# A change to a kernel

A Trainium2 kernel in raw Bass. Each change is traced through the code before it is run; then its result is given, and at the end why.

## The inputs

From the reference program:

~~~python
kernel_name = 'mk_adj_ffn_d2_adj_r2_7a8c9c'
~~~

The reference program's inputs, by name, type and shape:

~~~text
x: float32 [2048, 128]
adj: int32 [2048, 2048]
L0_gnn_W: float32 [128, 128]
L0_gnn_b: float32 [128]
L0_gnn_a: float32 [4, 64]
L0_ffn_Wg: float32 [8, 128]
L0_ffn_bg: float32 [8]
L0_ffn_W1: float32 [8, 512, 128]
L0_ffn_b1: float32 [8, 512]
L0_ffn_W2: float32 [8, 128, 512]
L0_ffn_b2: float32 [8, 128]
L1_gnn_W: float32 [128, 128]
L1_gnn_a: float32 [64, 1]
L1_ffn_route_id: int32 [64]
L1_ffn_Wi: float32 [256, 128]
L1_ffn_bi: float32 [256]
L1_ffn_Wr: float32 [2, 16, 256, 256]
L1_ffn_br: float32 [2, 16, 256]
L1_ffn_Ws: float32 [2, 1, 256, 256]
L1_ffn_bs: float32 [2, 1, 256]
L1_ffn_Wo: float32 [128, 256]
L1_ffn_bo: float32 [128]
~~~

## The kernel

This version passes the check below. Parts that the changes do not touch are left out, as marked.

~~~python
from contextlib import ExitStack
import numpy as np
import concourse.bass as bass
from concourse import mybir
ALU = mybir.AluOpType
ACT = mybir.ActivationFunctionType
F32 = mybir.dt.float32
BF16 = mybir.dt.bfloat16
I32 = mybir.dt.int32
AX_X = mybir.AxisListType.X
RMAX = bass.bass_isa.ReduceOp.max
P = 128
N = 2048
T = N // P
CT = 4
C = T // CT
CW = CT * P
H = 4
# ... lines 19 to 22 left out
QT = 4
Q = T // QT
E0 = 8
HC = 4
# ... lines 27 to 45 left out
    def event(self, name, by=1):
# ... lines 47 to 55 left out
def gnn_moe_stack(nc, a, out):
    with ExitStack() as ctx:
        def sb(name, shape, dt=F32):
            return ctx.enter_context(nc.sbuf_tensor(name, shape, dt))
        def sem(name):
            return ctx.enter_context(nc.semaphore(name))
        maskT = sb("maskT", [P, T, N], BF16)
        x = sb("x", [P, T, P])
        hT = sb("hT", [P, N])
        hTc = sb("hTc", [P, CW])
# ... lines 66 to 68 left out
        sbc = heads[:, 0:H * CW].rearrange("p (h i) -> p h i", h=H)
        v1 = heads[:, :].rearrange("p (t v) -> p t v", t=T)
        att = sb("att", [P, CT * 2 * VW])
        ysb = sb("ysb", [P, 3, CW])
# ... lines 73 to 76 left out
        ind = arena[:, 0:8192].bitcast(BF16).rearrange("p (q b j i) -> p q b j i", q=Q, b=2, j=QT)
        uf = maskT[:, :, N - 4 * H * V1:N].bitcast(F32).rearrange("p t (h b v) -> p t h b v", h=H, b=2)
        whx0 = arena[:, 8192:8192 + T * XC].rearrange("p (t k) -> p t k", t=T)
        w1 = arena[:, 8192:10240].rearrange("p (s e f) -> p s e f", s=2, e=2)
        w2 = arena[:, 10240:12288].rearrange("p (s e c d) -> p s e c d", s=2, e=2, c=HC)
        whx1 = arena[:, 0:3 * CT * XM].rearrange("p (s t k) -> p s t k", s=3, t=CT)
        wide = arena[:, 2048:2048 + 4 * WW].rearrange("p (s i) -> p s i", s=4)
        kept = maskT[:, :, 0:2 * KC * HID].bitcast(F32)
        thirds = maskT[:, :, 2 * KC * HID:2 * WW // 2].bitcast(F32)
        w_arena = arena[:, 4096:8192].rearrange("p (s k n) -> p s k n", s=2 * GT, k=KC)
        def w_second(t, g):
# ... lines 88 to 93 stand in the diff
        def in_arena(parts, *dims):
            n = int(np.prod(dims))
# ... lines 96 to 109 left out
        u6 = u.rearrange("p (h t b) s v -> p t h b s v", t=T, h=H)
        u2 = reg_b[:, :].bitcast(BF16).rearrange("p (g w) -> p g w", w=2 * VW)
# ... lines 112 to 118 stand in the diff
        wxs = [sb(f"wx{s}", [P, XM]) for s in range(2)]
        wsq = sb("wsq", [P, 2 * H + 1])
        wnorm = sb("wnorm", [P, 2 * H + 1])
# ... lines 122 to 128 stand in the diff
        bac = sb("bac", [P, 2 * H])
        bsum = sb("bsum", [P, H])
# ... lines 131 to 133 left out
        var = sb("var", [P, T])
        nhalf = sb("nhalf", [P, T])
# ... lines 136 to 142 stand in the diff
        arg = sb("arg", [P, T, H, 2])
        zt = sb("zt", [P, T, H])
# ... lines 145 to 153 left out
        wgT = sb("wgT", [P, E0])
        bg = sb("bg", [P, E0])
        b1 = sb("b1", [P, E0, HC])
        b2 = sb("b2", [E0, P])
        sc = sb("sc", [P, CT, E0])
        sc2 = sb("sc2", [P, CT, E0])
        first_i = sb("first_i", [P, E0], I32)
        first_w = sb("first_w", [P, E0])
        oh = sb("oh", [P, 2, CT, E0])
        key = sb("key", [P, CT, E0])
        gst = sb("gst", [P, 8, CT])
        comb = sb("comb", [P, CT, E0])
        routing = sb("routing", [P, CW])
        whole = routing[:, 0:CT * VW]
        combT = routing[0:E0, :].rearrange("e (t i) -> e t i", t=CT)
        ohx = routing[:, :].bitcast(BF16).rearrange("e (r i) -> e r i", r=2)
        route = sb("route", [1, N // GRP], I32)
        route16 = sb("route16", [P, N // GRP], I32)
        routef = sb("routef", [P, N // GRP])
# ... lines 173 to 175 left out
        onehot = sb("onehot", [P, N // GRP])
        bank = [ctx.enter_context(nc.psum_tensor(f"bank{b}", [P, 512], F32)) for b in range(8)]
        bankb = [t[:, :].bitcast(BF16) for t in bank]
        full = [sem(f"bank{b}_full") for b in range(8)]
# ... lines 180 to 182 left out
        s_x = [sem(f"x_chunk{c}_loaded") for c in range(C)]
        s_w = sem("first_projection_loaded")
# ... lines 185 to 191 stand in the diff
        s_sum = sem("routed_weights_added")
        s_skip = sem("skip_connection_added")
# ... lines 194 to 197 left out
        s_second = [sem(f"second_routed_layer_slot{r}_loaded") for r in range(4)]
        s_const = sem("constants_ready")
# ... lines 200 to 212 left out
        s_u = sem("values_ready")
        s_above = sem("scaled_logits_ready")
        s_g = sem("indicator_above_ready")
        s_ind = sem("indicator_quad_ready")
        s_indf = sem("indicator_quad_used")
# ... lines 218 to 227 left out
        s_probf = sem("probability_quad_used")
        s_wc = sem("shared_weights_summed")
# ... lines 230 to 236 stand in the diff
            ("bound", "weight_norms_ready"), ("score", "later_source_scores_ready"))}
# ... lines 238 to 250 stand in the diff
            return ap.unsqueeze(len(ap.shape)).to_broadcast([*ap.shape, n])
        def split(engine, h, then):
            f = uf[:, :, h, :, :]
            for b in range(2):
                engine.tensor_tensor(uf[:, :, h, b, 0:DH], whx0[:, :, h * DH:(h + 1) * DH],
                                     more(bd[:, :, h, b], DH), ALU.mult)
            then(engine.tensor_copy(uf[:, :, h, :, DH], bd[:, :, h, :]))
            then(engine.tensor_copy(u6[:, :, h, :, 0, :], f))
            then(engine.tensor_tensor(f, f, u6[:, :, h, :, 0, :], ALU.subtract))
            then(engine.tensor_copy(u6[:, :, h, :, 1, :], f))
# ... lines 261 to 266 stand in the diff
            for c in range(C):
                sp.dma_start(x[:, c * CT:(c + 1) * CT, :], xin[:, c * CT:(c + 1) * CT, :]).then_inc(s_x[c], 16)
            sp.wait_ge(s_const, NC)
# ... lines 270 to 276 left out
            sp.dma_start(bg[:, :], a["bg"].to_broadcast([P, E0])).then_inc(s_w2, 16)
            sp.dma_start(b1[:, :, :], a["b1"]).then_inc(s_w2, 16)
# ... lines 279 to 284 stand in the diff
            sp.wait_ge(s_u, H)
# ... lines 286 to 303 stand in the diff
                        sp.wait_ge(ev["y"], c * (E0 + 1) + (2 if h == 2 else 5))
                    load_pair(c, h, c < C - 1 or h < 2)
                    if c == C - 1 and h == 1:
                        for r in range(2):
                            sp.wait_ge(ev["score"], 2 + r)
                            sp.dma_start(rows_l1[:, bass.ts(r, CW)],
                                         hTc[r * GRP:r * GRP + H, :]).then_inc(s_spill, 16)
                        sp.wait_ge(s_spill, 16 * (C + 1))
                        for g in range(H):
                            sp.wait_ge(full[1], C * H - 1 if g < H - 1 else C * H)
                            sp.dma_start(rows1[:, g, 0:2 * CW],
                                         rows_l1[g:g + 1, :].to_broadcast([P, 2 * CW])).then_inc(s_row[g], 16)
                    if c == 1:
                        for n in range(h * L * QT, (h + 1) * L * QT):
# ... lines 318 to 341 left out
            sp.wait_ge(full[3], BANK3)
            load_second(0)
            load_second(1)
            for t in range(4, T):
                sp.wait_ge(full[3 + t % 2 * 2], (BANK5 if t % 2 else BANK3) + (t - 4) // 2 * (L + 1) + L)
                load_second(t)
        @block.gpsimd
        def _(pool):
            nc.gpsimd.memset(ident[:, :], 0.0).then_inc(s_pool, 1)
            for m in (asel[0], asel[1]):
                nc.gpsimd.memset(m[:, :], 0.0).then_inc(s_const, 1)
            nc.gpsimd.memset(ones[:, :], 1.0).then_inc(s_const, 1)
            for i, v in enumerate((SHIFT, SLOPE * SHIFT, -SHIFT, -SLOPE * SHIFT)):
                last = nc.gpsimd.memset(consts[:, i:i + 1], v)
            last.then_inc(s_const, 1)
            nc.gpsimd.iota(first_i[:, :], pattern=[[-1, E0]], base=E0, channel_multiplier=0).then_inc(s_pool, 1)
            nc.gpsimd.iota(chan_i[:, :], pattern=[[0, 1]], base=0, channel_multiplier=1).then_inc(s_pool, 1)
            pool.wait_ge(s_pool, 3)
            nc.gpsimd.affine_select(out=ident[:, :], in_=ident[:, :], compare_op=ALU.not_equal, fill=1.0,
                                    base=0, pattern=[[-1, P]], channel_multiplier=1).then_inc(s_pool, 1)
# ... lines 362 to 376 stand in the diff
                nc.gpsimd.tensor_tensor(xi, xi, brow.unsqueeze(1).to_broadcast([P, CT, P]),
# ... lines 378 to 385 stand in the diff
                pool.wait_ge(s_split, k.event("split"))
            pool.wait_ge(ev["score"], 1)
            nc.gpsimd.memset(hT[:, 0:2 * L * HID], 0.0).then_inc(s_clear, 1)
            def widen_bias(g):
                then(nc.gpsimd.tensor_copy(bpart, brs))
                then(nc.gpsimd.tensor_scalar(bpart, bpart, above_g[:, g - 1:g], None, ALU.mult))
                then(nc.gpsimd.tensor_tensor(brs, brs, bpart, ALU.add))
# ... lines 393 to 398 stand in the diff
                nc.gpsimd.tensor_tensor(xi, xi, ysb[:, e % 3, :].rearrange("p (t d) -> p t d", d=P),
                                        ALU.add).then_inc(s_acc, 1)
                if c == 0 and e == 1:
                    pool.wait_ge(s_br, 16 * 2 * PARTS)
                    then(nc.gpsimd.tensor_tensor(brs, brs, bsr, ALU.add))
                    for g in range(1, P // GRP):
                        then(nc.gpsimd.tensor_scalar(above_g[:, g - 1:g], chan[:, 0:1], float(g * GRP), -1.0,
                                                     ALU.is_ge, ALU.mult))
# ... lines 407 to 410 left out
                if c == 0 and e == PARTS + 2:
                    then(nc.gpsimd.tensor_scalar(above_g[:, :], above_g[:, :], float(GRP), None, ALU.mult))
# ... lines 413 to 419 left out
                if c == 2 and e in (1, 2, 3, 4):
# ... lines 421 to 423 left out
                    pool.dma_start(routed[:, l, :, o:o + P], ident[:, :].unsqueeze(1).to_broadcast([P, E1, P]),
# ... lines 425 to 435 left out
            def select(t):
                pool.wait_ge(full[3], BANK3 + (t - 2) // 2 * (L + 1) + 1)
# ... lines 438 to 464 left out
        def _(pe):
            k = Count()
            mm = nc.tensor.matmul
            def use(b, event):
                if b in k.bank:
                    name, v = k.freed(b)
                    pe.wait_ge(ev[name], v)
                k.fill(b, event)
            def ln_transpose(b=6, src=xn):
                pe.wait_ge(s_xn, k.event("xn"))
                use(b, "hTc")
                for i in range(CT):
                    last = nc.tensor.transpose(bank[b][:, i * P:(i + 1) * P], src[:, i, :], ident[:, :])
# ... lines 478 to 493 stand in the diff
                    b = banks[i // 2]
                    if i % 2 == 0:
                        use(b, "proj")
# ... lines 497 to 499 left out
                    if i % 2:
                        last.then_inc(full[b], 1)
            def source_row(h, c):
                b = 6 + h % 2
                use(b, "rows")
                mm(bank[b][:, :], wrep[:, h, :], hT[:, bass.ts(c, CW)], start=True,
                   stop=True).then_inc(full[b], 1)
            def attend(h):
                use(0, "att")
                use(1, "att")
                for q in range(Q):
                    pe.wait_ge(s_ind, k.event("ind"))
                    for j in range(QT):
                        t = q * QT + j
                        for i in range(CT):
# ... lines 515 to 520 left out
                            if t == T - 1 and i % 2:
                                last.then_inc(full[i // 2], 1)
                    if q < Q - 1:
                        last.then_inc(s_indf, 1)
            def attend_whole(h):
                pe.wait_ge(s_u, h + 1)
                use(2, "att")
# ... lines 528 to 532 left out
                last.then_inc(full[2], 1)
            def attend_first(h):
                use(0, "att")
                use(1, "att")
                for q in range(Q):
                    pe.wait_ge(s_ind, k.event("ind"))
                    for j in range(QT):
                        t = q * QT + j
                        for i in range(CT):
# ... lines 542 to 545 left out
                            if t == T - 1 and i % 2:
                                last.then_inc(full[i // 2], 1)
                    if q < Q - 1:
                        last.then_inc(s_indf, 1)
            def scores(src=xn):
# ... lines 551 to 556 left out
                last.then_inc(full[4], 1)
            def combine_weights():
# ... lines 559 to 562 left out
                last.then_inc(full[6], 1)
            def combine(b=5):
# ... lines 565 to 568 left out
                last.then_inc(full[b], 1)
            def first_layer(pair):
                s = pair % 2
                pe.wait_ge(s_wp[s], k.event(f"pair{s}", 32))
                for e in (2 * pair, 2 * pair + 1):
                    for c in range(HC):
                        b = HB[c]
                        use(b, "hid")
                        mm(bank[b][:, :], w1[:, s, e % 2, c * P:(c + 1) * P], hTc[:, :], start=True,
                           stop=True).then_inc(full[b], 1)
            def second_layer(pair):
                s = pair % 2
                for e in (2 * pair, 2 * pair + 1):
                    b = 4 + e % 2
                    use(b, "y")
                    pe.wait_ge(ev["hid"], k.at("hid") - (HC if e % 2 == 0 else 0))
                    for i in range(CT):
                        for c in range(HC):
                            last = mm(bank[b][:, i * P:(i + 1) * P], hid[:, e % 2, c, i * P:(i + 1) * P],
                                      w2[:, s, e % 2, c, :], start=(c == 0), stop=(c == HC - 1))
                    last.then_inc(full[b], 1)
                    if e == 0:
                        combine_weights()
            pe.wait_ge(s_const, NC)
            pe.wait_ge(s_w, 16 * NW)
            pe.wait_ge(s_brep, 1)
            use(6, "ext")
            mm(bank[6][:, 0:8], wnat[0], asel[0][:, :], start=True, stop=True)
            mm(bank[6][:, 8:16], wnat[1], asel[1][:, :], start=True, stop=True)
            mm(bank[6][:, 16:24], brep, asel[0][:, :], start=True, stop=True).then_inc(full[6], 1)
            ln_transpose(6, xn)
            pe.wait_ge(ev["ext"], 1)
# ... lines 601 to 605 left out
            for h in range(H):
                source_row(h, 0)
# ... lines 608 to 622 stand in the diff
                    use(4, "score")
                    for c in range(1, C):
# ... lines 625 to 632 stand in the diff
                for h in range(H):
                    attend(h)
# ... lines 635 to 639 left out
            def row_scores(c, b):
                pe.wait_ge(ev["hTc"], 2 * C + c)
                use(b, "score")
                mm(bank[b][0:H, :], wxs[1][:, P:P + H], hT[:, bass.ts(c, CW)], start=True,
                   stop=True).then_inc(full[b], 1)
# ... lines 645 to 663 left out
            def attend_wide(g):
                if g == 0:
                    for b in range(WT // 3):
                        use(b, "att")
                pe.wait_ge(s_v1, g // 2 + 1)
                for t in (2 * g, 2 * g + 1):
                    pe.wait_ge(s_wide, t + 1)
                    for i in range(WT):
# ... lines 672 to 674 left out
                        if t == T - 1 and i % 3 == 2:
                            last.then_inc(full[b], 1)
                if g < T // 2 - 2:
                    last.then_inc(s_widef, 1)
            def attend1(t):
# ... lines 680 to 683 left out
                for i in range(CT):
# ... lines 685 to 687 left out
                    if t == T - 1 and i >= 2:
                        last.then_inc(full[b], 1)
# ... lines 690 to 694 left out
            def hidden(i):
# ... lines 696 to 700 left out
                last.then_inc(full[b], 1)
# ... lines 702 to 706 left out
            def layer(t, l):
# ... lines 708 to 722 left out
                last.then_inc(full[b], 1)
            def turn(i):
# ... lines 725 to 730 left out
                last.then_inc(full[b], 1)
            def output(i):
# ... lines 733 to 738 left out
                last.then_inc(full[b], 1)
# ... lines 740 to 743 left out
            def first(e):
                if e % 2 == 0:
                    pe.wait_ge(s_wp[e // 2 % 2], k.event(f"pair{e // 2 % 2}", 32))
                for c in range(HC):
                    b = HT[(e * HC + c) % len(HT)]
                    use(b, "hid")
                    mm(bank[b][:, :], w1[:, e // 2 % 2, e % 2, c * P:(c + 1) * P], hTc[:, :], start=True,
                       stop=True).then_inc(full[b], 1)
            def second(e):
                use(4, "y")
                pe.wait_ge(ev["hid"], (C - 1) * E0 * HC + (e + 1) * HC)
# ... lines 755 to 758 left out
                last.then_inc(full[4], 1)
# ... lines 760 to 829 left out
        def _(act):
            k = Count()
            af = nc.scalar.activation
            def got(b):
                act.wait_ge(full[b], k.event(f"full{b}"))
            def ln_out(c=None, b=6):
# ... lines 836 to 847 stand in the diff
                    got(b)
                    n = whx.shape[2]
                    af(whx[:, c * CT + 2 * half:c * CT + 2 * half + 2, :],
                       bank[b][:, 0:2 * XM].rearrange("p (t k) -> p t k", t=2)[:, :, 0:n],
                       ACT.Copy).then_inc(ev["proj"], 1)
            def source_row(h):
                got(6 + h % 2)
                af(sbc[:, h, :], bank[6 + h % 2][:, :], ACT.Copy).then_inc(ev["rows"], 1)
            def source_rows1(c):
                for h in range(H):
                    got(6 + h % 2)
                    af(rows1[:, h, c * CW:(c + 1) * CW] if c < 3 else rows3[h], bank[6 + h % 2][:, :], ACT.Exp,
                       bias=nmx[:, h:h + 1], scale=SLOPE).then_inc(ev["rows"], 1)
            def whole_sums():
# ... lines 862 to 864 left out
                got(2)
                af(whole, bank[2][:, 0:CT * VW], ACT.Copy).then_inc(ev["att"], 1)
            def sums(*widths, to=att):
# ... lines 868 to 871 left out
                for b, w in enumerate(widths):
                    got(b)
                    af(to[:, o:o + w], bank[b][:, 0:w], ACT.Copy).then_inc(ev["att"], 1)
# ... lines 875 to 879 left out
            def scores():
                ln_out()
                got(4)
                af(sc[:, :, :], bank[4][:, 0:CT * E0].rearrange("p (t e) -> p t e", e=E0),
                   ACT.Copy).then_inc(ev["sc"], 1)
            def gate():
                act.wait_ge(s_gap, k.event("gap"))
                af(gst[:, 3, :], gst[:, 2, :], ACT.Exp).then_inc(s_gex, 1)
            def combine_weights():
                got(6)
                af(combT[:, :, :], bank[6][0:E0, :].rearrange("p (t i) -> p t i", i=P),
                   ACT.Copy).then_inc(ev["combT"], 1)
            def combine(b=5):
                y_slot(3)
                got(b)
                af(ysb[:, 2, :], bank[b][:, :], ACT.Copy).then_inc(ev["y"], 1)
# ... lines 896 to 922 left out
            af(bac[:, :], bank[6][:, 16:24], ACT.Copy).then_inc(ev["ext"], 1)
# ... lines 924 to 928 left out
            for h in range(H):
                if h == H - 1:
                    act.wait_ge(s_arg, 1)
                    af(bd[:, :, :, 0], dsh[:, :, :], ACT.Exp, bias=consts[:, 0:1])
                    af(bd[:, :, :, 1], dsh[:, :, :], ACT.Exp, bias=consts[:, 1:2], scale=SLOPE).then_inc(s_exp, 1)
                source_row(h)
            got(6)
            af(wnorm[:, :], bank[6][:, 0:2 * H + 1], ACT.Copy).then_inc(ev["bound"], 1)
            act.wait_ge(s_arg, 2)
            af(ab[:, :, :, 0], arg[:, :, :, 0], ACT.Exp, bias=consts[:, 2:3])
            af(ab[:, :, :, 1], arg[:, :, :, 1], ACT.Exp, bias=consts[:, 3:4]).then_inc(s_exp, 1)
            def above(n, h, q):
                b = (n + 1) % 2 if n < H else 1
                user = n - 2 if n <= H else n - 1
                if user >= 0 and q < Q - 1:
                    act.wait_ge(s_indf, user * (Q - 1) + q + 1)
                elif user >= 0:
                    act.wait_ge(full[1], user + 1)
                if n >= H:
                    act.wait_ge(s_row[h], 16 * (n // H))
                for j in range(QT):
                    last = af(ind[:, q, b, j, :], sbc[:, h, :], ACT.Relu, bias=nd[:, q * QT + j, h:h + 1],
                              scale=BIG)
                last.then_inc(s_above, 1)
            def head(c, h):
                if c and c * H + h + 1 < C * H:
                    above(c * H + h + 1, (h + 1) % H, 1)
# ... lines 956 to 958 left out
                ready = (h,) if c else ((), (0, 1), (2,), (3,))[h]
# ... lines 960 to 989 stand in the diff
                first_layer(0)
                gate()
                for h in range(H):
# ... lines 993 to 995 left out
                    for e in (2 * h, 2 * h + 1):
                        above(c * H + h + 1, (h + 1) % H, 2 + e % 2)
# ... lines 998 to 1000 left out
            def row_scores(c, b):
                act.wait_ge(s_nmx, 1)
                got(b)
                af(hTc[c * GRP:c * GRP + H, :], bank[b][0:H, :], ACT.Exp, bias=nmx_col[c * GRP:c * GRP + H, :],
# ... lines 1005 to 1010 left out
            for h in range(H):
# ... lines 1012 to 1022 left out
                if h < H - 1:
                    above((C - 1) * H + h + 1, h + 1, 2)
                    above((C - 1) * H + h + 1, h + 1, 3)
# ... lines 1026 to 1031 left out
            def exponents(c):
# ... lines 1033 to 1037 left out
                af(v1[:, tiles, P], whx1[:, c % 3, :, XC], ACT.Exp, bias=nmx[:, H:H + 1]).then_inc(s_exp, 1)
# ... lines 1039 to 1044 left out
            def first(e):
                for c in range(HC):
                    b = HT[(e * HC + c) % len(HT)]
                    got(b)
                    af(hid[:, e % 2, c, :], bank[b][:, :], ACT.Relu, bias=b1[:, e, c:c + 1]).then_inc(ev["hid"], 1)
# ... lines 1050 to 1088 left out
            def layer(i):
                b = 3 + i % 2 * 2
                got(b)
                af(hn[:, i % 2, :], bank[b][:, 0:HID], ACT.Relu).then_inc(ev["htt"], 1)
            def turn(i, l):
                b = 2 + i % 2 * 2
                got(b)
                af(htt[:, i % 2, l + 1, :], bank[b][:, 0:HID], ACT.Copy).then_inc(ev["htt"], 1)
            def output(i):
# ... lines 1098 to 1100 left out
                af(ysb[:, 0, i * P:(i + 1) * P], bank[b][:, 0:P], ACT.Copy).then_inc(ev["y"], 1)
# ... lines 1102 to 1131 left out
        def _(dve):
            k = Count()
            v = nc.vector
            def then(ins):
                ins.then_inc(s_dve, 1)
                dve.wait_ge(s_dve, k.event("dve"))
# ... lines 1138 to 1166 left out
            def norm(c, unit, to=xn):
                dve.wait_ge(ev["hTc"], unit)
                then(statistics(c * CT))
                deviations(CT)
                scale(c * CT, to)
            def norms(n, unit):
# ... lines 1173 to 1176 left out
                dve.wait_ge(ev["hTc"], unit)
                for c in range(2):
                    scale(c * CT, (xn, odiv)[(c + n) % 2], c * CT)
            for c in range(C):
                dve.wait_ge(s_x[c], 16)
                last = statistics(c * CT, c * CT)
                if c == 0:
                    dve.wait_ge(s_const, NC)
                    dve.wait_ge(s_bcol, 16)
                    v.tensor_scalar(brep, ones[:, :], bcol[:, 0:1], None, ALU.mult).then_inc(s_brep, 1)
            then(last)
            deviations(T)
            for c in range(C):
                if c >= 2:
                    dve.wait_ge(ev["hTc"], c - 1)
                scale(c * CT, (xn, odiv)[c % 2], c * CT)
            dve.wait_ge(ev["ext"], 1)
            def replicate(s):
                for h in range(H):
                    v.tensor_scalar(wrep[:, h, :], ones[:, :], wxs[s][:, P + h:P + h + 1], None,
                                    ALU.mult).then_inc(s_rep, 1)
# ... lines 1198 to 1200 left out
            then(v.tensor_scalar(wm, wm, 1.0 / H, None, ALU.mult))
            v.tensor_tensor(wsq[:, :], wxs[1][:, P:XM], wxs[1][:, P:XM], ALU.mult).then_inc(s_wsq, 1)
            then(v.tensor_tensor(bsum[:, :], bac[:, 0:H], bac[:, H:2 * H], ALU.add))
# ... lines 1204 to 1226 stand in the diff
                            dve.wait_ge(full[1], n)
                        last = v.tensor_tensor(ind[:, q, 0, :, :], maskT[:, q * QT:(q + 1) * QT, cs],
                                               ind[:, q, 1, :, :], ALU.min)
                    else:
                        if c:
                            dve.wait_ge(s_row[h], 16 * c)
                        else:
                            dve.wait_ge(ev["rows"], n + 1)
                        dve.wait_ge(s_indf, (n - 1) * (Q - 1) + 1)
                        for t in range(QT):
                            last = v.scalar_tensor_tensor(ind[:, 0, 0, t, :], sbc[:, h, :], thr[:, t, h:h + 1],
                                                          maskT[:, t, cs], ALU.is_gt, ALU.mult)
                    last.then_inc(s_g, 1)
                    dve.wait_ge(s_g, (n - H) * Q + (q + 1))
                    v.tensor_tensor(ind[:, q, 1, :, :], maskT[:, q * QT:(q + 1) * QT, cs], ind[:, q, 0, :, :],
                                    ALU.subtract).then_inc(s_ind, 1)
# ... lines 1243 to 1249 stand in the diff
            g0 = gmax[:, :].unsqueeze(1).to_broadcast([P, T, H])
            v.tensor_tensor(dsh[:, :, :], D0, g0, ALU.subtract).then_inc(s_arg, 1)
            then(v.tensor_tensor(gb[:, :], gmax[:, :], bsum[:, :], ALU.add))
            then(v.tensor_tensor(zt[:, :, :], S0, gb[:, :].unsqueeze(1).to_broadcast([P, T, H]), ALU.add))
            then(v.scalar_tensor_tensor(zm[:, :, :], zt[:, :, :], SLOPE, zt[:, :, :], ALU.mult, ALU.max))
            v.tensor_tensor(arg[:, :, :, 0], zt[:, :, :], zm[:, :, :], ALU.subtract)
            v.scalar_tensor_tensor(arg[:, :, :, 1], zt[:, :, :], SLOPE, zm[:, :, :], ALU.mult,
                                   ALU.subtract).then_inc(s_arg, 1)
            dve.wait_ge(s_exp, 1)
# ... lines 1259 to 1265 stand in the diff
                v.tensor_scalar(var[:, 0:H], wnorm[:, 0:H], float(P), None, ALU.mult)
                then(v.tensor_scalar(var[:, H:H + 1], wnorm[:, 2 * H:2 * H + 1], float(P), None, ALU.mult))
                inverse_root(H + 1)
                then(v.tensor_tensor(var[:, 0:H + 1], var[:, 0:H + 1], rstd[:, 0:H + 1], ALU.mult))
                v.tensor_tensor(step[:, 0:H], ident[:, 0:H], ident[:, GRP:GRP + H], ALU.add)
                then(v.tensor_scalar(nmx[:, 0:H], var[:, 0:H], -SLOPE, LIFT, ALU.mult, ALU.add))
                then(v.tensor_tensor(step[:, 0:H], step[:, 0:H], nmx[:, 0:H], ALU.mult))
                v.reduce_sum(nmx_col[:, :], step[:, 0:H], AX_X)
                v.tensor_scalar(nmx[:, H:H + 1], var[:, H:H + 1], -1.0, None, ALU.mult).then_inc(s_nmx, 1)
            def merge(c, h):
# ... lines 1276 to 1285 left out
                then(v.tensor_tensor(wred[:, :, :].rearrange("p (t b) v -> p t b v", b=2),
                                     red[:, :, :].rearrange("p (t b) v -> p t b v", b=2),
                                     more(ab[:, bass.ts(c, CT), h, :], V1), ALU.mult))
# ... lines 1289 to 1291 left out
                then(v.tensor_tensor(odiv[:, :, 0:DH], num[:, :, 0:DH], more(rden[:, 0:CT], DH), ALU.mult))
                xo = x[:, bass.ts(c, CT), h * DH:(h + 1) * DH]
                then(v.tensor_tensor(xo, xo, odiv[:, :, 0:DH], ALU.add))
            def best(c, unit):
                dve.wait_ge(ev["sc"], unit - C + 1)
                dve.wait_ge(s_w2, 16 * NW2)
                fw = first_w[:, :].unsqueeze(1).to_broadcast([P, CT, E0])
                then(v.tensor_tensor(sc[:, :, :], sc[:, :, :], bg[:, :].unsqueeze(1).to_broadcast([P, CT, E0]),
                                     ALU.add))
                src = sc
                for r in range(2):
                    then(v.tensor_reduce(gst[:, r, :], src[:, :, :], AX_X, ALU.max))
                    then(v.tensor_tensor(key[:, :, :], src[:, :, :], more(gst[:, r, :], E0), ALU.is_equal))
                    then(v.tensor_tensor(key[:, :, :], key[:, :, :], fw, ALU.mult))
                    then(v.tensor_reduce(gst[:, 4, :], key[:, :, :], AX_X, ALU.max))
                    then(v.tensor_tensor(oh[:, r, :, :], key[:, :, :], more(gst[:, 4, :], E0), ALU.is_equal))
                    if r == 0:
                        then(v.scalar_tensor_tensor(sc2[:, :, :], oh[:, 0, :, :], NEG, sc[:, :, :], ALU.mult,
# ... lines 1310 to 1312 left out
            def gate(c, unit):
# ... lines 1314 to 1316 left out
                then(v.tensor_tensor(gst[:, 7, :], gst[:, 3, :], gst[:, 6, :], ALU.mult))
                v.tensor_tensor(key[:, :, :], oh[:, 1, :, :], more(gst[:, 7, :], E0), ALU.mult)
                then(v.tensor_tensor(sc2[:, :, :], oh[:, 0, :, :], more(gst[:, 6, :], E0), ALU.mult))
# ... lines 1320 to 1328 left out
                if h == 1:
                    split(v, 3, then)
# ... lines 1331 to 1337 stand in the diff
                gate(c - 1, c - 1 + C)
                if c == 1:
                    score_bounds()
                for h in range(1, H):
                    indicate(c, h)
                    if c == C - 1 and h == H - 1:
                        dve.wait_ge(ev["hTc"], 2 * C + 1)
                    merge(c, h - 1)
                    if c == C - 1 and h == H - 2:
                        dve.wait_ge(s_acc, 2 * (E0 + 1))
                        norms(2, 2 * C - 1)
            replicate(1)
            dve.wait_ge(s_acc, (C - 1) * (E0 + 1))
# ... lines 1351 to 1353 left out
            def products(h, tiles, slots, row, columns, ready):
                before = k.at("step") - len(tiles)
                for j, t in enumerate(tiles):
# ... lines 1357 to 1359 left out
                    last = v.scalar_tensor_tensor(p, row, nd[:, t, h:h + 1], p if h else maskT[:, t, columns],
                                                  ALU.max, ALU.mult)
# ... lines 1362 to 1373 left out
            def last_tiles(first, n):
                if first >= 8:
                    dve.wait_ge(s_probf, first // QT - 1)
# ... lines 1377 to 1388 left out
            dve.wait_ge(ev["rows"], 2 * H)
# ... lines 1390 to 1397 left out
            dve.wait_ge(s_acc, C * (E0 + 1))
# ... lines 1399 to 1402 left out
            dve.wait_ge(ev["rows"], 3 * H)
# ... lines 1404 to 1418 left out
            dve.wait_ge(ev["hTc"], 2 * C + 5)
# ... lines 1420 to 1456 left out
~~~

## The check

Each version is built for the chip and then run in the instruction-level simulator with its race detector on. The run must end, and the outputs must be finite and agree with the reference within bounds. A version can fail by a data race, a semaphore race, a deadlock, NaN or inf, wrong values, a read of memory that it has not written, or a refusal by the build. The simulator fills memory that was never written with NaN and refuses most reads of bytes that still belong to an earlier tile. The race detector takes semaphore waits and drains, with what follows from them, as order. Queue order serves between TensorE's matmuls and transposes, except in the row-tile case below; on another engine it does not order a compute instruction's write after an earlier compute instruction's read, whatever the distance. It also counts as data races, when nothing orders them, two engines on one PSUM bank and 32-partition quadrant, reads included; two matmuls from different row tiles of one tiling mode into one bank and quadrant; and two Pool instructions in which different Q7 cores both read or both write the same 16 partitions, the cores being counted from each operand's start partition. A wait on an engine's compute instruction covers its earlier compute instructions. Most reads of SBUF or PSUM bytes last written under another tensor's name are refused, padding included.

## Change 1, to the kernel above

~~~diff
--- before.py
+++ after.py
@@ -88,6 +88,7 @@
             m = t % 2 * GT + g
             return w_arena[:, m, :, :] if t % 4 < 2 else thirds[:, KC * m:KC * (m + 1), :]
         routed = nc.dram_tensor("routed_sums", (P, L, E1, KC * HID), F32, kind="Internal").ap()
+        mask_rows = nc.dram_tensor("mask_rows", (N, N + P), BF16, kind="Internal").ap()
         later_rows = nc.dram_tensor("source_rows", (C - 1, H, CW), F32, kind="Internal").ap()
         rows_l1 = nc.dram_tensor("second_layer_rows", (H, 2 * CW), F32, kind="Internal").ap()
         at = [8192]
@@ -112,7 +113,6 @@
         rows1 = reg_b[:, :].rearrange("p (h i) -> p h i", h=H)[:, :, 0:WW]
         rows3 = [hT[:, h * CW:(h + 1) * CW] for h in range(H - 1)] + [ysb[:, 1, :]]
         reg_c = sb("reg_c", [P, 4096])
-        adj = reg_c[:, :].bitcast(BF16).rearrange("p (s j) -> p s j", s=4)
         hid = reg_c[:, :].rearrange("p (e c i) -> p e c i", e=2, c=HC)
         w_first = reg_c[:, :].rearrange("p (s k n) -> p s k n", s=2 * GT, k=KC)
         prob = arena[:, 0:4096].rearrange("p (s i) -> p s i", s=8)
@@ -122,7 +122,6 @@
         asel = [sb(f"asel{s}", [P, 2 * H]) for s in range(2)]
         wrep = sb("wrep", [P, H, P])
         ident = sb("ident", [P, P])
-        identb = sb("identb", [P, P], BF16)
         ones = sb("ones", [P, P])
         consts = sb("consts", [P, 4])
         bcol = sb("bcol", [P, 1])
@@ -136,7 +135,7 @@
         step = sb("step", [P, T])
         rstd = sb("rstd", [P, T])
         nd = sb("nd", [P, T, H])
-        thr = sb("thr", [P, 2 * QT, H])
+        thr = sb("thr", [P, QT, H])
         dsh = sb("dsh", [P, T, H])
         bd = sb("bd", [P, T, H, 2])
         ab = sb("ab", [P, T, H, 2])
@@ -185,7 +184,8 @@
         s_w2 = sem("small_weights_loaded")
         s_wp = [sem(f"expert_pair_slot{r}_loaded") for r in range(2)]
         s_w1 = sem("second_mixture_loaded")
-        s_adj = [sem(f"adj_slot{r}_loaded") for r in range(4)]
+        s_cast = [sem(f"mask_rows_mod4_{r}_stored") for r in range(4)]
+        s_mask = [sem(f"mask_rows_mod4_{r}_transposed") for r in range(CT)]
         s_spill = sem("later_source_scores_stored")
         s_row = [sem(f"source_row{h}_loaded") for h in range(H)]
         s_shared = sem("shared_weights_copied")
@@ -230,7 +230,7 @@
         s_ohx = sem("onehot_chunk_ready")
         s_out = sem("output_stored")
         ev = {name: sem(what) for name, what in (
-            ("ext", "score_weights_ready"), ("mask", "mask_half_row_ready"), ("hTc", "chunk_transposed"),
+            ("ext", "score_weights_ready"), ("hTc", "chunk_transposed"),
             ("proj", "projected_half_chunk_ready"), ("rows", "source_row_ready"), ("att", "attention_sums_ready"),
             ("sc", "gate_scores_ready"), ("combT", "combine_weights_transposed"), ("hid", "hidden_block_ready"),
             ("y", "weighted_output_ready"), ("htt", "hidden_tile_ready"),
@@ -238,13 +238,11 @@
         NW = 4 + 2 * H + 1
         NW2 = 6
         NW1 = 4
-        NC = 8
-        ROWS = (range(5, 8), range(8, 11), range(11, 14), range(14, T))
-        MASK_BANKS = ((6, 7), (3, 5))
+        NC = 7
         HB = (2, 3, 6, 7)
         HT = (5, 6, 7)
-        BANK3 = T // 2 + C + (C - 1) * E0 + 1
-        BANK5 = T // 2 + (C - 1) * (E0 // 2 + 1) + len(range(0, E0 * HC, len(HT))) + C
+        BANK3 = C + (C - 1) * E0 + 1
+        BANK5 = (C - 1) * (E0 // 2 + 1) + len(range(0, E0 * HC, len(HT))) + C
         FFN_Y = C * (E0 + 1)
         block = ctx.enter_context(nc.Block())
         def more(ap, n):
@@ -261,6 +259,9 @@
             if h:
                 engine.wait_ge(s_u, h)
             engine.tensor_tensor(u6[:, :, h, :, 2, :], f, u6[:, :, h, :, 1, :], ALU.subtract).then_inc(s_u, 1)
+        def mask_ready(engine, c):
+            for r in range(CT):
+                engine.wait_ge(s_mask[r], 16 * (c + 1))
         @block.sync
         def _(sp):
             xin = a["x"].rearrange("(t p) d -> p t d", p=P)
@@ -279,6 +280,12 @@
             sp.dma_start(b2[:, :], a["b2"]).then_inc(s_w2, 16)
             sp.dma_start(route[:, :], a["route"]).then_inc(s_w2, 16)
             sp.dma_start(route16[:, :], a["route"].to_broadcast([P, N // GRP])).then_inc(s_w2, 16)
+            def transpose_rows(rows):
+                for r in rows:
+                    sp.wait_ge(s_cast[r % 4], 16 * (r // 4 + 1))
+                    sp.dma_start(maskT[:, :, r * P:(r + 1) * P], mask_rows[r * P:(r + 1) * P, 0:N],
+                                 transpose=True).then_inc(s_mask[r % CT], 16)
+            transpose_rows(range(CT + 1))
             sp.wait_ge(ev["score"], 1)
             for c in range(1, C):
                 sp.dma_start(later_rows[c - 1], hTc[(c - 1) * GRP:(c - 1) * GRP + H, :]).then_inc(s_spill, 16)
@@ -286,18 +293,24 @@
             sp.wait_ge(s_arg, 2)
             def load_pair(c, h, wait):
                 if wait:
-                    sp.wait_ge(full[5], T // 2 + c * (H + 1) + (h if h >= 2 else h - 1))
+                    sp.wait_ge(full[5], c * (H + 1) + (h if h >= 2 else h - 1))
                 e = slice(2 * h, 2 * h + 2)
                 sp.dma_start(w1[:, h % 2, :, :], a["w1T"][:, e, :]).then_inc(s_wp[h % 2], 16)
                 sp.dma_start(w2[:, h % 2, :, :, :], a["w2T"][:, e, :, :]).then_inc(s_wp[h % 2], 16)
             for h in range(H):
+                if h >= 2:
+                    transpose_rows(range(2 * CT + 2 * (h - 2), 2 * CT + 2 * (h - 1)))
                 load_pair(0, h, h >= 2)
+                if h == 0:
+                    transpose_rows(range(CT + 1, CT + 3))
                 if h == 1:
+                    transpose_rows(range(CT + 3, 2 * CT))
                     sp.wait_ge(s_clear, 1)
                     for g in range(PARTS):
                         rows = slice(g * GRP, g * GRP + E1)
                         sp.dma_start(brs[rows, :], a["br"]).then_inc(s_br, 16)
                         sp.dma_start(bsr[rows, :], a["bs"].to_broadcast([E1, L * HID])).then_inc(s_br, 16)
+            transpose_rows(range(3 * CT, T))
             for c in range(1, C):
                 for h in range(H):
                     if c == C - 1 and h >= 2:
@@ -362,15 +375,15 @@
             nc.gpsimd.tensor_copy(first_w[:, :], first_i[:, :]).then_inc(s_const, 1)
             nc.gpsimd.tensor_copy(chan[:, :], chan_i[:, :]).then_inc(s_const, 1)
             pool.wait_ge(s_pool, 4)
-            nc.gpsimd.tensor_copy(identb[:, :], ident[:, :]).then_inc(s_const, 1)
             nc.gpsimd.memset(pmax[:, :], 0.0).then_inc(s_const, 1)
-            def load_rows(r):
-                if r >= 4:
-                    pool.wait_ge(full[5 if r % 2 else 7], (r - 4) // 2 + 1 + (0 if r % 2 else H // 2))
-                pool.dma_start(adj[:, r % 4, :], a["adj"][r * P:(r + 1) * P, :]).then_inc(s_adj[r % 4], 16)
+            def cast_rows(r):
+                rows = slice(r * P, (r + 1) * P)
+                if r >= CT:
+                    pool.wait_ge(s_mask[r % CT], 16 * (r // CT))
+                pool.dma_start(mask_rows[rows, 0:N], a["adj"][rows, :]).then_inc(s_cast[r % 4], 16)
             pool.wait_ge(s_w, 16 * NW)
-            for r in range(4):
-                load_rows(r)
+            for r in range(CT):
+                cast_rows(r)
             for c in range(C):
                 pool.wait_ge(s_xn, c + 1)
                 xi = x[:, c * CT:(c + 1) * CT, :]
@@ -378,8 +391,8 @@
                                         ALU.add).then_inc(s_xb, 1)
             pool.wait_ge(s_pm, 1)
             nc.gpsimd.partition_all_reduce(gmax[:, :], pmax[:, :], P, RMAX).then_inc(s_gm, 1)
-            for r in range(4, T):
-                load_rows(r)
+            for r in range(CT, 2 * CT):
+                cast_rows(r)
             k = Count()
             def then(ins):
                 ins.then_inc(s_split, 1)
@@ -393,6 +406,8 @@
             for n in range(FFN_Y):
                 c, e = divmod(n, E0 + 1)
                 pool.wait_ge(ev["y"], n + 1)
+                if n < 2 * CT:
+                    cast_rows(2 * CT + n)
                 if e:
                     pool.wait_ge(s_acc, n)
                 xi = x[:, c * CT:(c + 1) * CT, :]
@@ -478,16 +493,6 @@
                 last.then_inc(full[b], 1)
             def normalised():
                 pe.wait_ge(ev["hTc"], k.at("hTc"))
-            def mask_rows(r):
-                pe.wait_ge(s_adj[r % 4], 16 * (r // 4 + 1))
-                for half in range(2):
-                    b = MASK_BANKS[r % 2][half]
-                    use(b, "mask")
-                    for j in range(T // 2):
-                        jt = half * T // 2 + j
-                        last = nc.tensor.transpose(bankb[b][:, j * P:(j + 1) * P],
-                                                   adj[:, r % 4, jt * P:(jt + 1) * P], identb[:, :])
-                    last.then_inc(full[b], 1)
             def project(s, c, banks=(2, 3)):
                 pe.wait_ge(ev["hTc"], (2 * C - 1, 2 * C, 2 * C + 1, 2 * C + 3)[c] + 1 if s else c + 1)
                 for i in range(CT):
@@ -608,15 +613,10 @@
             pe.wait_ge(s_wsq, 1)
             use(6, "bound")
             mm(bank[6][:, 0:2 * H + 1], ones[:, :], wsq[:, :], start=True, stop=True).then_inc(full[6], 1)
-            for r in range(CT):
-                mask_rows(r)
-            pe.wait_ge(ev["mask"], 2 * CT)
+            mask_ready(pe, 0)
             attend_whole(0)
-            mask_rows(CT)
             for h in range(H):
                 attend_first(h)
-                for r in ROWS[h][:2]:
-                    mask_rows(r)
                 if h < H - 1:
                     attend_whole(h + 1)
                 if h == 0:
@@ -625,8 +625,6 @@
                         last = mm(bank[4][(c - 1) * GRP:(c - 1) * GRP + H, :], wxs[0][:, P:P + H],
                                   hT[:, bass.ts(c, CW)], start=True, stop=True)
                     last.then_inc(full[4], 1)
-                for r in ROWS[h][2:]:
-                    mask_rows(r)
             def chunk0(c):
                 scores()
                 first_layer(0)
@@ -836,12 +834,6 @@
                 got(b)
                 af(hTc[:, :] if c is None else hT[:, c * CW:(c + 1) * CW], bank[b][:, :],
                    ACT.Copy).then_inc(ev["hTc"], 1)
-            def mask_rows(r):
-                for half in range(2):
-                    b = MASK_BANKS[r % 2][half]
-                    got(b)
-                    af(maskT[:, half * 8:(half + 1) * 8, r * P:(r + 1) * P],
-                       bankb[b].rearrange("p (j i) -> p j i", i=P), ACT.Copy).then_inc(ev["mask"], 1)
             def project(whx, c, banks=(2, 3)):
                 for half in range(2):
                     b = banks[half]
@@ -960,30 +952,21 @@
                 for g in ready if c < C - 1 else ():
                     act.wait_ge(s_spill, 16 * (C - 1))
                     act.dma_start(sbc[:, g, :], later_rows[c, g:g + 1, :].to_broadcast([P, CW])).then_inc(s_row[g], 16)
-            for r in range(CT):
-                mask_rows(r)
             for h in range(2):
-                for q in (2, 3):
+                for q in range(Q):
                     above(h, h, q)
-            mask_rows(CT)
             act.wait_ge(s_xb, C)
             for h in range(H):
                 head(0, h)
-                if h == 2:
-                    act.wait_ge(s_u, H)
+                quads = range(Q) if h < 2 else range(1, 2) if h == 2 else range(2, Q)
+                for q in quads:
+                    above(min(h + 2, H), (h + 2) % H if h < H - 1 else 0, q)
                 if h == 0:
                     got(4)
                     for c in range(1, C):
                         part = slice((c - 1) * GRP, (c - 1) * GRP + H)
                         last = af(hTc[part, :], bank[4][part, :], ACT.Copy)
                     last.then_inc(ev["score"], 1)
-                rows = list(ROWS[h])
-                quads = ((2, 3), (2, 3), (1, 2, 3), ())[h]
-                for j in range(3):
-                    for q in quads[j:j + 1]:
-                        above(h + 2, (h + 2) % H, q)
-                    for r in rows[j:j + 1]:
-                        mask_rows(r)
             act.wait_ge(s_w2, 16 * NW2)
             def chunk0(c):
                 scores()
@@ -1204,23 +1187,14 @@
             def indicate_first(h):
                 for q in range(Q):
                     to = ind[:, q, (h + 1) % 2, :, :]
-                    if q < 2:
-                        if h >= 2:
-                            dve.wait_ge(s_indf, (h - 2) * (Q - 1) + q + 1)
-                        for j in range(QT):
-                            t = q * QT + j
-                            last = v.scalar_tensor_tensor(to[:, j, :], sbc[:, h, :], thr[:, t, h:h + 1],
-                                                          maskT[:, t, 0:CW], ALU.is_gt, ALU.mult)
-                    else:
-                        dve.wait_ge(s_above, 2 * h + q - 1)
-                        last = v.tensor_tensor(to, maskT[:, q * QT:(q + 1) * QT, 0:CW], to, ALU.min)
-                    last.then_inc(s_ind, 1)
+                    dve.wait_ge(s_above, h * Q + q + 1)
+                    v.tensor_tensor(to, maskT[:, q * QT:(q + 1) * QT, 0:CW], to, ALU.min).then_inc(s_ind, 1)
             def indicate(c, h, quads=range(Q)):
                 n = c * H + h
                 cs = bass.ts(c, CW)
                 for q in quads:
                     if q:
-                        dve.wait_ge(s_above, 2 * H + (n - H) * (Q - 1) + q)
+                        dve.wait_ge(s_above, Q * H + (n - H) * (Q - 1) + q)
                         if n == H and q < Q - 1:
                             dve.wait_ge(s_indf, (n - 1) * (Q - 1) + q + 1)
                         elif n == H:
@@ -1243,7 +1217,7 @@
             dve.wait_ge(ev["proj"], 2 * C)
             S0, D0 = whx0[:, :, P:P + H], whx0[:, :, P + H:P + 2 * H]
             then(v.tensor_tensor(nd[:, :, :], D0, bsum[:, :].unsqueeze(1).to_broadcast([P, T, H]), ALU.add))
-            then(v.tensor_scalar(thr[:, :, :], nd[:, 0:2 * QT, :], -1.0, None, ALU.mult))
+            then(v.tensor_scalar(thr[:, :, :], nd[:, 0:QT, :], -1.0, None, ALU.mult))
             then(v.tensor_scalar(nd[:, :, :], nd[:, :, :], BIG, None, ALU.mult))
             v.tensor_reduce(pmax[:, :], D0.rearrange("p t h -> p h t"), AX_X, ALU.max).then_inc(s_pm, 1)
             dve.wait_ge(s_gm, 1)
@@ -1259,7 +1233,7 @@
             split(v, 0, then)
             split(v, 1, then)
             dve.wait_ge(ev["rows"], H)
-            dve.wait_ge(ev["mask"], 2 * CT)
+            mask_ready(dve, 0)
             def score_bounds():
                 dve.wait_ge(ev["bound"], 1)
                 then(v.tensor_tensor(wnorm[:, 0:H], wnorm[:, 0:H], wnorm[:, H:2 * H], ALU.max))
@@ -1331,7 +1305,7 @@
             for c in range(1, C):
                 merge(c - 1, H - 1)
                 norm(c - 1, c - 1 + C)
-                dve.wait_ge(ev["mask"], c * 2 * CT + 2 * CT)
+                mask_ready(dve, c)
                 indicate(c, 0, range(2))
                 best(c - 1, c - 1 + C)
                 indicate(c, 0, range(2, Q))
~~~

### Trace

**1. Hunks in order.**
- New DRAM tensor `mask_rows` (2048 × 2176, BF16).
- The `adj` view of `reg_c` and the tensor `identb` are removed. `thr` shrinks from 8 to 4 tiles.
- `s_adj` (4) is replaced by `s_cast` (4) and `s_mask` (4). `ev["mask"]` goes.
- `NC` goes from 8 to 7. `BANK3`, `BANK5` and the `full[5]` wait of `load_pair` lose `T // 2`.
- `mask_ready(engine, c)` waits for all four `s_mask` at `16 * (c + 1)`.
- SP issues the 16 transposing DMAs into `maskT`.
- Pool casts `adj` DRAM to DRAM: rows 0-3, rows 4-7, then rows 8-15 in the accumulation loop.
- PE and ACT lose `mask_rows` (banks 6, 7, 3, 5). ACT loses a wait on `s_u`.
- ACT issues `above` for all quads of the first chunk, and `indicate_first` uses only `ALU.min`.
- The `s_above` base becomes `Q * H`.

**2. Constants.** `s_const` increments are: asel 2, ones 1, consts 1, first_w 1, chan 1, pmax 1. That makes 7, equal to `NC`. The old mask banks were (6,7) for even rows and (3,5) for odd rows, so banks 3 and 5 each lose 8 fills, which is `T // 2`. `load_pair`, `BANK3` and `BANK5` all drop 8. Other printed fills go through `k.fill` and `k.event`, which count in program order. Literal counts for banks 6 and 7 in left-out lines cannot be checked.

**3. Legality of the new DMAs.** The cast is issued from `pool`, and the Trainium skill's DMA page allows a casting DMA only there. The transposes are issued from `sp`, with 2-byte elements, 128 partitions, an SBUF destination and 256-byte column offsets. The source is [128, 2048] and the destination [128, 16, 128]: element [p, t, i] should be `adj[i, t*128+p]`, which is the layout the removed PE path produced. The Trainium skill does not say how a 3-D destination is taken, so some build risk stays. All printed transposes sit on SP, one stream, so the page's corruption of two transposing streams does not arise. The 128 pad columns of each DRAM row are never read.

**4. Can a cast or transpose semaphore be met by the wrong increment?** Take residue 0.
- Cast 0 brings `s_cast[0]` to 16, and transpose 0 waits for 16 and brings `s_mask[0]` to 16.
- Cast 4 waits for `s_mask[0] >= 16`, then brings `s_cast[0]` to 32. Transpose 4 waits for 32.
- Cast 12 waits for 48, and transpose 12 waits for 64.

Each semaphore has one DMA in flight. `pool.wait_ge(s_mask[r % CT], 16 * (r // CT))` closes the question. `mask_ready(dve, 3)` at 64 covers rows 3, 7, 11 and 15 as well as the rest.

**5. Does a transpose overwrite `uf`?** `uf` lies in `maskT` columns from `N - 4*H*V1`. With V1 = DH + 1 = 33 that is column 1520, inside row tile 11. Row tiles 0-4 write columns below 640, before any `s_u` wait. Rows 5 to 15 follow `sp.wait_ge(s_u, H)`. In `split`, each last operation waits for `s_u >= h` before its own increment, so 4 means that all four splits have finished. The removed ACT wait guarded ACT's own writes of `maskT`, which are gone.

**6. Start-up cycle?** SP's `transpose_rows(range(CT + 1))` needs cast 4, which follows `s_pm` and the all-reduce on Pool. `s_pm` needs the projections and DVE only, and the x and weight loads were issued earlier. Pool's casts 5-7 need `s_mask[1..3] >= 16`, from transposes 1-3 in SP's first batch. The splits run on DVE, `s_u` can reach 4, and SP proceeds. No cycle here.

**7. The middle of SP's queue.**
- Rows 5 and 6 follow pair 0. Row 7 follows pair 1, and their casts are already out.
- At h = 2, rows 8 and 9 precede pair 2. Casts 8 and 9 are at n = 0 and 1 with `ev["y"] >= 1` and `2`, i.e. both experts of pair 0. Pair 2 may load only after `full[5] >= 2`, so pair 0's outputs cannot need it.
- Cast 9 stands before Pool's `s_br` wait, and SP issued those DMAs at h = 1.
- At h = 3, rows 10 and 11 need y of 3 and 4 (the combine and the first expert of pair 1). Pair 3 itself waits for `full[5] >= 3`, pair 1's second expert, which comes later.
- Rows 12-15 need y of 5 to 8. The eighth is an expert of pair 3, loaded just before. Throttle values: cast 12 needs row 8, cast 15 needs row 11, both transposed.

DVE needs rows 4-7 for chunk 1, which need no y. Chunk 2 needs y of 4 and chunk 3 y of 8, both from chunk 0's mixture, which runs beside chunk 1's attention. PE's exact interleave is left out; the slot waits support this order.

**8. Counts of `s_above`.** Before the loop, h = 0 and 1 give 8. Iteration h = 0 issues n = 2 (12) and h = 1 issues n = 3 (16). Iteration h = 2 issues n = 4, q = 1 (17), and h = 3 issues q = 2, 3 (19). `indicate_first(h)` waits for `h * Q + q + 1`, 1 to 16. `indicate(1, 0)` at q = 1 waits for 16 + 0 + 1 = 17, which agrees.

**9. Buffers of `ind`.** `above(n)` writes b = (n + 1) % 2, the slot that `indicate_first` reads. For n = 2, b = 1, user 0: `s_indf >= q + 1`, then `full[1] >= 1` for q = 3. At n = 3, user 1: 4, 5, 6 and `full[1] >= 2`. For n = 4, user 2, q = 1 waits for 8. Each follows `head(0, h)`, so PE has issued that attention. The in-place `min` on DVE follows `s_above`, and PE reads after `s_ind`. The first writes of q = 0, 1 now come earlier; `in_arena` offsets start at 8192, above `ind`'s 0..8191. Left-out views cannot be checked.

**10. Does ACT read `sbc` and `nd` safely without the intervening mask copies?** Before `above(0, 0, 0)` stands `got(6)` for the bound matmul, whose `use(6, "bound")` awaits the release of bank 6 by row h = 2. So rows 0-2 have completed. Row 3 is read in iteration 1, after attention that followed `dve.wait_ge(ev["rows"], H)`. `nd` precedes `s_arg >= 2`. The reload of `sbc[:, 0:2]` at `head(0, 1)` waits for `s_spill`, which follows `score`, issued by ACT after `above(0..2)`. Head 3's `sbc` is reloaded at `head(0, 3)`; the attention waits inside `head` are left out, though DVE no longer reads it there.

**11. Values.** `thr` now covers tiles 0-3, and `indicate` reads `thr[:, t]` for t below QT only. `Relu(BIG * (s + d))` capped by the mask is the form that quads 2 and 3 already used, and `nd` is scaled for all T tiles. PE's `attend_whole(0)` reads chunk 0's mask after `mask_ready(pe, 0)`. `hid` in `reg_c` has lost an earlier tenant and gained none. SBUF use falls.

**12. Weighing.** No printed line gives a cycle, an unordered pair or a wrong count. The riskiest access is the transposing DMA into `maskT` over the old `uf` columns, closed by `sp.wait_ge(s_u, H)`. The next is the ring of y, cast and transpose with the pair loads, closed by the position of `load_pair(0, 2)` before rows 10 and 11. What remains is the builder's view of the 3-D transpose and left-out counts. The forecast is a pass.

Verdict before the run: it passes the check (chance of passing: 79 in 100).

### Result

The version passed the check. It also gave the right result on a Trainium2 chip.

## Why change 1 passed

A near version failed with a semaphore race:

~~~text
SemaphoreRace: Pool (I-1430) waits for semaphore $124 mask_rows_transposed >= 16, which can be met by SP (I-72) (incremented it to 16) and also by SP (I-78) (incremented it to 64): on hardware the wait may pass after either.
~~~

From that version to this one:

~~~diff
--- before.py
+++ after.py
@@ -186,5 +186,5 @@
         s_w1 = sem("second_mixture_loaded")
         s_cast = [sem(f"mask_rows_mod4_{r}_stored") for r in range(4)]
-        s_mask = sem("mask_rows_transposed")
+        s_mask = [sem(f"mask_rows_mod4_{r}_transposed") for r in range(CT)]
         s_spill = sem("later_source_scores_stored")
         s_row = [sem(f"source_row{h}_loaded") for h in range(H)]
@@ -260,4 +260,7 @@
                 engine.wait_ge(s_u, h)
             engine.tensor_tensor(u6[:, :, h, :, 2, :], f, u6[:, :, h, :, 1, :], ALU.subtract).then_inc(s_u, 1)
+        def mask_ready(engine, c):
+            for r in range(CT):
+                engine.wait_ge(s_mask[r], 16 * (c + 1))
         @block.sync
         def _(sp):
@@ -282,5 +285,5 @@
                     sp.wait_ge(s_cast[r % 4], 16 * (r // 4 + 1))
                     sp.dma_start(maskT[:, :, r * P:(r + 1) * P], mask_rows[r * P:(r + 1) * P, 0:N],
-                                 transpose=True).then_inc(s_mask, 16)
+                                 transpose=True).then_inc(s_mask[r % CT], 16)
             transpose_rows(range(CT + 1))
             sp.wait_ge(ev["score"], 1)
@@ -376,4 +379,6 @@
             def cast_rows(r):
                 rows = slice(r * P, (r + 1) * P)
+                if r >= CT:
+                    pool.wait_ge(s_mask[r % CT], 16 * (r // CT))
                 pool.dma_start(mask_rows[rows, 0:N], a["adj"][rows, :]).then_inc(s_cast[r % 4], 16)
             pool.wait_ge(s_w, 16 * NW)
@@ -388,5 +393,4 @@
             nc.gpsimd.partition_all_reduce(gmax[:, :], pmax[:, :], P, RMAX).then_inc(s_gm, 1)
             for r in range(CT, 2 * CT):
-                pool.wait_ge(s_mask, 16 * (r - CT + 1))
                 cast_rows(r)
             k = Count()
@@ -610,5 +614,5 @@
             use(6, "bound")
             mm(bank[6][:, 0:2 * H + 1], ones[:, :], wsq[:, :], start=True, stop=True).then_inc(full[6], 1)
-            pe.wait_ge(s_mask, 16 * CT)
+            mask_ready(pe, 0)
             attend_whole(0)
             for h in range(H):
@@ -1230,5 +1234,5 @@
             split(v, 1, then)
             dve.wait_ge(ev["rows"], H)
-            dve.wait_ge(s_mask, 16 * CT)
+            mask_ready(dve, 0)
             def score_bounds():
                 dve.wait_ge(ev["bound"], 1)
@@ -1302,5 +1306,5 @@
                 merge(c - 1, H - 1)
                 norm(c - 1, c - 1 + C)
-                dve.wait_ge(s_mask, 16 * (c + 1) * CT)
+                mask_ready(dve, c)
                 indicate(c, 0, range(2))
                 best(c - 1, c - 1 + C)
~~~

The easiest place to break was the completion count of the transposes. SP issues rows 0 to 3 without waiting for one another, so several may be in flight. In the near version all of them did `.then_inc(s_mask, 16)`, and Pool waited `s_mask >= 16 * (r - CT + 1)`. The message shows Pool's wait for 16, which either SP I-72 (to 16) or I-78 (to 64) can meet; these are likely rows 0 and 3. Per the Trainium skill's DMA page, increments of DMAs in flight mix, so where a wait counts only some of them, one semaphore is needed per in-flight slot.

Here row r increments `s_mask[r % CT]`. `pool.wait_ge(s_mask[r % CT], 16 * (r // CT))` holds cast r until transpose r − 4 has completed, and transpose r waits for cast r on `s_cast[r % 4]`. So each `s_mask[r]` and each `s_cast[r]` has at most one DMA in flight, and each multiple of 16 names one row. The throttle now sits in `cast_rows`, so it also covers rows 8 to 15, which had no mask wait there before. `mask_ready` waits for all four semaphores.

The trace in hindsight. Step 4 decided it: it walked residue 0 through rows 0, 4 and 12 and quoted the line that keeps one DMA per semaphore. Step 12 is false in one place: "closed by the position of `load_pair(0, 2)` before rows 10 and 11". By step 7's own count those rows need y of 3 and 4, from the combine and pair 1, so `load_pair(0, 1)` matters; rows 12 to 15 need y up to 8 and stand after `load_pair(0, 3)`. The result settles the doubts on the 3-D transpose, the literal bank counts and the views over `ind`. Step 10's reload of head 3 and step 7's PE interleave rested on left-out lines.

To carry over. When a change adds a stream of DMAs that count on a semaphore, check that no two in flight share it where a wait counts only one of them, by tracing which wait holds back the next DMA of each residue. Do this for every row, the late ones included.
